# A change to a kernel

A Trainium2 kernel in raw Bass. Each change is traced through the code before it is run; then its result is given, and at the end why.

## The inputs

From the reference program:

~~~python
kernel_name = 'mk_xattn_ffn_d2_seqx_r8_d4d31c'
~~~

The reference program's inputs, by name, type and shape:

~~~text
x: float32 [16, 128, 128]
ctx_1024: float32 [16, 128, 128]
L0_xattn_Wq: float32 [128, 8]
L0_xattn_bq: float32 [8]
L0_xattn_Wout: float32 [128, 128]
L0_xattn_bout: float32 [128]
L0_ffn_fc1_A: float32 [32, 128, 64]
L0_ffn_fc1_B: float32 [32, 64, 512]
L0_ffn_fc2_A: float32 [32, 512, 64]
L0_ffn_fc2_B: float32 [32, 64, 128]
L0_ffn_fc1_logits: float32 [32]
L0_ffn_fc2_logits: float32 [32]
L1_xattn_Wq: float32 [128, 128]
L1_xattn_bq: float32 [128]
L1_xattn_Wk: float32 [128, 128]
L1_xattn_bk: float32 [128]
L1_xattn_Wv: float32 [128, 128]
L1_xattn_bv: float32 [128]
L1_xattn_Wo: float32 [128, 128]
L1_xattn_bo: float32 [128]
L1_ffn_w_r1: float32 [128, 32]
L1_ffn_b_r1: float32 [32]
L1_ffn_w_r2: float32 [32, 8]
L1_ffn_b_r2: float32 [8]
L1_ffn_w_h1: float32 [128, 32]
L1_ffn_b_h1: float32 [32]
L1_ffn_w_h2: float32 [32, 1]
L1_ffn_b_h2: float32 [1]
L1_ffn_expert_w1: float32 [8, 256, 64]
L1_ffn_expert_b1: float32 [8, 64]
L1_ffn_expert_w2: float32 [8, 64, 384]
L1_ffn_expert_b2: float32 [8, 384]
L1_ffn_w_s1: float32 [256, 64]
L1_ffn_b_s1: float32 [64]
L1_ffn_w_s2: float32 [64, 384]
L1_ffn_b_s2: float32 [384]
L1_ffn_shared_weight: float32 []
L1_ffn_w_f1: float32 [128, 256]
L1_ffn_b_f1: float32 [256]
L1_ffn_w_f2: float32 [256, 128]
L1_ffn_b_f2: float32 [128]
L1_ffn_integration_weight: float32 [128]
L1_ffn_mu: float32 [128]
~~~

## The kernel

This version passes the check below. Parts that the changes do not touch are left out, as marked.

~~~python
import numpy as np
import concourse.bass as bass
from concourse import mybir
from contextlib import ExitStack
B, S, D = 16, 128, 128
T = B * S
CH = 512
NCH = T // CH
BPC = CH // S
DH, HEADS = 8, 16
NF = S // 2 + 1
TOPK = int(2 * np.log(256))
PRIM, RANK, FF = 32, 64, 512
KC = PRIM * RANK // 128
FT = FF // 128
E, H, HT = 8, 64, 4
# ... lines 17 to 29 left out
PACK_B = [("ew1", 128, 2 * E * H), ("ws1", 128, 4 * H), ("wq", 128, D),
          ("wf1", 128, 2 * D), ("wh1", 128, 4 * 32), ("wh1f", 128, 32), ("bq", 128, 1),
          ("wr1", 128, 32), ("br1", 32, 1), ("wr2", 33, E), ("bh1", 128, 1),
          ("wh2", 128, 1), ("bh2", 128, 1), ("eb1", 128, HT), ("bs1", 128, 1), ("bf1", 128, 2),
          ("wf2", 128, 2 * D), ("bf2", 128, 1), ("iw", 128, 1), ("mu", 128, 1), ("sw", 128, 1),
          ("tile_expert", 128, HT), ("bias_expert", 128, 1), ("iota", 128, E), ("others", 128, 128),
          ("sel_e", 128, 3), ("bs2", 128, 3)]
PACK_C = [("ew2", 128, HT * 3 * D), ("ws2", 128, 3 * D), ("eb2", 128, 3 * D)]
# ... lines 38 to 43 left out
def build(nc, d_xtok, d_xT, d_ctxT, d_packA, d_packB, d_packC, d_a1, d_b1, d_a2, d_b2, d_out):
    F, BF, U32 = mybir.dt.float32, mybir.dt.bfloat16, mybir.dt.uint32
    FR = mybir.dt.float32r
# ... lines 47 to 52 left out
    with ctx:
        def sb(name, shape, dt=F):
            return ctx.enter_context(nc.sbuf_tensor(name, shape, dt))
        sems = {}
        def sem(name):
            if name not in sems:
                sems[name] = ctx.enter_context(nc.semaphore(name))
            return sems[name]
# ... lines 61 to 63 left out
        xT = sb("xT", [128, T])
        ctxT_at = (nc.sbuf_base + 31) // 32 * 32
        ctxT = sb("ctxT", [128, T])
# ... lines 67 to 70 left out
        a1_f = sb("a1", [128, KC * D])
        b2_at = (nc.sbuf_base + 31) // 32 * 32
        b2_f = sb("b2", [128, KC * D])
        a1 = a1_f[:, :].rearrange("p (k d) -> p k d", k=KC)
# ... lines 75 to 90 left out
        ps = ctx.enter_context(nc.psum_tensor("ps", [128, 8 * CH], F))
# ... lines 92 to 127 left out
        lrs = sb("lrs", [128, 2, BPC])
# ... lines 129 to 131 left out
        zT = zz[:, 2 * CH:4 * CH].rearrange("p (a n) -> p a n", a=2)
        hB = hB_f[:, :].rearrange("p (a f n) -> p a f n", a=2, f=FT)
        att = ring[:, 0:10 * CH].rearrange("p (w a n) -> p w a n", w=5, a=2)
        qT = att[:, 0]
        bqs = sb("bqs", [128, 1])
        bvo = sb("bvo", [128, 1])
        nmax = sb("nmax", [128, 2, BPC])
        nms = sb("nms", [128, 2, BPC])
        prob = att[:, 2].rearrange("p a (b k) -> p a b k", b=BPC)
        psum_ = sb("psum_", [128, 2, BPC])
        prec = sb("prec", [128, 2, BPC])
# ... lines 143 to 149 stand in the diff
        ident_h = nc.alloc_sbuf_tensor_at("ident_h", [128, 128], BF, offset=pA_at + 4 * (colA["sf"][1] // 8 * 8))
        rt = sb("rt", [128, 7, B])
        pq_2 = sb("pq", [128, 2, 2 * BPC])
        sq_2 = sb("sq", [128, 2, 2 * BPC])
        swc = sb("swc", [128, 8])
        cf2 = sb("cf2", [128, 2, B])
        minus_1 = sb("minus_1", [128, 2 * BPC])
        IDX0 = 14 * CH
        idx = ring[:, IDX0:IDX0 + T].bitcast(BF).rearrange("p (c a n) -> p c a n", c=NCH, a=2)
        m72 = xtok_f[:, 0:T // 2].bitcast(BF)
        cb = hB_f[:, :].rearrange("p (c a n) -> p c a n", c=NCH, a=2)
# ... lines 161 to 164 left out
        brem = ctxT[:, 2 * CH:2 * CH + 6 * D]
# ... lines 166 to 168 left out
        vT = a1_f
        hid_f = sb("hid", [128, HT * CH])
        hid = hid_f[:, :].rearrange("p (f n) -> p f n", f=HT)
        hs = wz[:, 2 * CH:3 * CH]
        hsh = sb("hsh", [128, 2, CH], FR)
        hm = (wz[:, 0:2 * CH].rearrange("p (k n) -> p k n", k=2),
              ring[:, IDX0 + T:IDX0 + T + 2 * CH].rearrange("p (k n) -> p k n", k=2))
        hm_even_at = (nc.sbuf_base + 31) // 32 * 32
        hm_even = sb("hm_even", [128, 2, NT, CH], FR)
        packC = nc.alloc_sbuf_tensor_at("packC", [128, nC], F, offset=hm_even_at)[:, :]
        def C(name):
            r, at, n = colC[name]
            return packC[0:r, at:at + n]
        last_w = nc.alloc_sbuf_tensor_at("last_w", [128, 6 * CH], F, offset=hm_even_at)[:, :]\
            .rearrange("p (a k n) -> p a k n", a=2, k=3)
        hm_odd = nc.alloc_sbuf_tensor_at("hm_odd", [128, 2, NT, CH], FR, offset=ring_at)
        ew2_hi = sb("ew2_hi", [128, HT * 3 * D], FR)
# ... lines 186 to 191 stand in the diff
        w1x_hi = placed("w1x_hi", W1C, b2_at)
        w1x_lo = placed("w1x_lo", W1C, pB_at + 4 * colB["ew1"][1])
        x_hi, x_lo = (placed(n, CH, xtok_at + 4 * (2 + i) * CH) for i, n in enumerate(("x_hi", "x_lo")))
        wf1_hi = placed("wf1_hi", 2 * D, b2_at + 4 * (W1C + CH))
        wf1_lo = placed("wf1_lo", 2 * D, pA_at + 4 * (nA - 2 * D))
        wh1_hi = sb("wh1_hi", [128, 128], FR)[:, :]
        wh1_lo = placed("wh1_lo", 128, pB_at + 4 * colB["wh1"][1])
        wh2s = sb("wh2s", [128, 1], FR)
        xn_hi, xn_lo = placed("xn_hi", CH, ctxT_at + 4 * 3 * CH), placed("xn_lo", CH, zz_at + 4 * 2 * CH)
        h1s = placed("h1s", CH, kv_at + 4 * 7 * CH)
        v_hi, v_lo = placed("v_hi", CH, b2_at + 4 * W1C), placed("v_lo", CH, pA_at)
# ... lines 203 to 205 left out
        al = ctxT[:, 0:3 * CH].rearrange("p (k n) -> p k n", k=3)
# ... lines 207 to 209 left out
        rr = ctxT[:, 3 * CH:4 * CH]
        res = xT
        def ck(c):
            return slice(c * CH, (c + 1) * CH)
        ident = A("ident")
        block = ctx.enter_context(nc.Block())
        def hid_bank(s, j):
            if s <= 1:
                return bank[((2, 3), (7, 6))[s][order(s).index(j) % 2]]
            return bank[(6, 7)[j % 2]]
        def order(s):
# ... lines 221 to 228 stand in the diff
            return bank[2 + g % 2][:, 0:VB * VK].rearrange("p (b n) -> p b n", b=VB)
        STEPS = ITER * NCH
        ALPHA, BETA, GATE = 0, 1, 2
        def parts(s):
            return (BETA, GATE) if s < NCH else (BETA, ALPHA, GATE)
        def group(s, i):
            return 2 * s + i if s < NCH else 2 * NCH + 3 * (s - NCH) + i
        def group_of(s, part):
            return group(s, parts(s).index(part))
        def owner(n):
            s = next(r for r in range(STEPS) if n < group(r, len(parts(r))))
            return s, parts(s)[n - group(s, 0)]
        LAST = group(STEPS - 1, 2)
        def group_ps(n):
            at = (n + 1) % 2 * 3 * CH
            return ps[:, at:at + 3 * CH].rearrange("p (k n) -> p k n", k=3)
        HC = CH // 2
        def cut(i):
            return slice(i * HC, (i + 1) * HC)
        def refined(engine, n):
# ... lines 249 to 254 stand in the diff
            for which, c in (("att", t - 1), ("ffn", t + 2), ("rt", t - 2)):
                if 0 <= c < NCH:
                    LN[which, c] = len(LN)
        @block.sync
        def _(sp):
            for dst, src, name in ((pA[:, :], d_packA, "in_A"),
                                   (ctxT[:, 0:T // 2], d_ctxT[:, 0:T // 2], "in_ctx_0"),
                                   (ctxT[:, T // 2:T], d_ctxT[:, T // 2:T], "in_ctx_1"),
                                   (xtok[:, :, :], d_xtok, "in_xtok"), (xT[:, :], d_xT, "in_x"),
                                   (a1[:, :, :], d_a1, "in_a1")):
                sp.dma_start(dst, src).then_inc(sem(name), 16)
            for i in range(4):
                sp.dma_start(b1_piece(i), d_b1[:, i * KP:(i + 1) * KP, :]).then_inc(sem(f"in_b1_{i}"), 16)
            sp.dma_start(b2[:, :, :], d_b2).then_inc(sem("in_b2"), 16)
            for f in range(FT):
                if f:
                    sp.wait_ge(sem("w1_piece"), f)
# ... lines 272 to 277 stand in the diff
            for i in range(2):
                part = slice((NCH - 1) * CH + i * HC, (NCH - 1) * CH + (i + 1) * HC)
                sp.wait_ge(sem("res"), NCH + i)
                sp.dma_start(d_out[:, part], res[:, part]).then_inc(sem("out"), 16)
            sp.wait_ge(sem("out"), 16 * (NCH + 1))
        @block.gpsimd
        def _(pool):
            pool.memset(mhalf[:, :], -0.5).then_inc(sem("mhalf"), 1)
            pool.memset(ones[:, :], 1.0).then_inc(sem("ones"), 1)
            pool.memset(minus_1[:, :], -1.0).then_inc(sem("minus_1"), 1)
            pool.wait_ge(sem("mhalf"), 1)
            pool.wait_ge(sem("veps"), 1)
            pool.tensor_tensor(rstd[:, :], veps[:, :], mhalf[:, :], ALU.pow).then_inc(sem("rstd"), 1)
            pool.wait_ge(sem("rstd"), 1)
            pool.wait_ge(sem("v_ps"), VG)
            pool.wait_ge(sem("k_ps"), NCH)
            pool.memset(r1[32:33, :, :], 1.0).then_inc(sem("r1one"), 1)
            pool.wait_ge(sem("r1one"), 1)
            for n in range(3 * NCH):
                pool.wait_ge(sem("lve"), n + 1)
                pool.tensor_tensor(lrs[:, n % 2, :], lve[:, n % 2, :], mhalf[:, 0:BPC], ALU.pow)\
                    .then_inc(sem("lrs"), 1)
            pooled = [0]
            def link(ins):
                pooled[0] += 1
                ins.then_inc(sem("pool_chain"), 1)
                pool.wait_ge(sem("pool_chain"), pooled[0])
            def weigh(c):
                t = slice(c * BPC, (c + 2) * BPC)
                pq, sq = pq_2[:, :, :], sq_2[:, :, :]
                pool.wait_ge(sem("de"), c // 2 + 1)
                pool.wait_ge(sem("first"), c // 2 + 1)
                link(pool.tensor_scalar(pq[:, 1, :], rt[:, 6, t], 1.0, None, ALU.add))
                link(pool.tensor_tensor(pq[:, 0, :], pq[:, 1, :], minus_1[:, :], ALU.pow))
                link(pool.tensor_tensor(pq[:, 1, :], rt[:, 6, t], pq[:, 0, :], ALU.mult))
                link(pool.tensor_scalar(pq, pq, swc[:, 4:5], None, ALU.mult))
                link(pool.tensor_tensor(sq, pq, rt[:, 5, t].unsqueeze(1).to_broadcast([128, 2, 2 * BPC]), ALU.mult))
                link(pool.tensor_tensor(pq, pq, sq, ALU.subtract))
                for k in range(2):
                    pool.tensor_tensor(cf2[:, k, t], sq[:, k, :], pq[:, 1 - k, :], ALU.add)\
                        .then_inc(sem("cf2"), 1)
                pool.wait_ge(sem("cf2"), c + 2)
# ... lines 320 to 329 stand in the diff
            for i, n in enumerate(("log1", "log2")):
                act.activation(lg_e[:, i, :], A(n), ACT.Exp, bias=lg_n[:, i:i + 1],
                               accum_out=lg_n[:, 2 + i:3 + i]).then_inc(sem("lge"), 1)
            act.wait_ge(sem("cw_ps"), 1)
            act.activation(cw[:, :, :], bank[1][0:NF, 0:2 * D].rearrange("p (a d) -> p a d", a=2),
                           ACT.Copy).then_inc(sem("cw"), 1)
            act.wait_ge(sem("wvo_ps"), 1)
            act.activation(A("wv"), bank[6][:, 0:D], ACT.Copy).then_inc(sem("wvo"), 1)
            for g in range(VG):
                b0, nb = g * VB, min(VB, B - g * VB)
                act.wait_ge(sem("v_ps"), g + 1)
                act.wait_ge(sem("k8"), g + 1)
                act.activation(vtok[:, b0:b0 + nb, :], vk_bank(g)[:, 0:nb, 0:D], ACT.Copy)\
                    .then_inc(sem("v"), 1)
            for c in range(NCH):
                act.wait_ge(sem("k_ps"), c + 1)
                act.activation(kT[:, ck(c)], bank[6 + c % 2][:, :], ACT.Identity, bias=A("bk"))\
# ... lines 347 to 349 left out
            act.wait_ge(sem("w1_ps"), 1)
            act.activation(w1[:, :], bank[6][:, :], ACT.Copy).then_inc(sem("w1"), 1)
            act.wait_ge(sem("y_ps"), 1)
            act.activation(yb[:, :], bank[4][:, 0:128], ACT.Identity, bias=A("bout")).then_inc(sem("yb"), 1)
            def ln_evac(which, c, dst):
                act.wait_ge(sem("zt_ps"), LN[which, c] + 1)
                act.activation(dst, bank[6][:, :], ACT.Copy).then_inc(sem("z"), 1)
# ... lines 357 to 371 left out
            def q_evac(c):
# ... lines 373 to 377 left out
                act.activation(qT[:, c % 2, :], bank[5][:, :], ACT.Identity, bias=bqs[:, 0:1], scale=SCALE)\
# ... lines 379 to 387 left out
            def r1_gelu(c):
# ... lines 389 to 391 left out
                act.activation(r1[0:32, c % 2, :], router_bank(c)[0:32, :], ACT.Gelu, bias=W("br1"))\
                    .then_inc(sem("r1"), 1)
            def second_exp(c):
                act.wait_ge(sem("dl"), c // 2 + 1)
                t = slice(c * BPC, (c + 2) * BPC)
                act.activation(rt[:, 6, t], rt[:, 4, t], ACT.Exp).then_inc(sem("de"), 1)
            def expand_evac(c, ba, bb):
                for k in range(2):
                    act.wait_ge(sem("idx_ps"), 2 * c + k + 1)
                    act.activation(idx[:, c, k, :], bank[(ba, bb)[k]][:, :], ACT.Copy)\
                        .then_inc(sem("idx"), 1)
            def weights_evac(c, ba, bb):
                for k in range(2):
                    act.wait_ge(sem("c_ps"), 2 * c + k + 1)
                    act.activation(cb[:, c, k, :], bank[(ba, bb)[k]][:, :], ACT.Copy).then_inc(sem("cb"), 1)
            def hidden_gelus(s, tiles=range(HT + 1)):
                for j in tiles:
                    act.wait_ge(sem("hid_ps"), 5 * s + order(s).index(j) + 1)
                    if j == HT:
                        if s >= 1:
                            act.wait_ge(sem("hsl"), s)
                        act.activation(hs, hid_bank(s, HT), ACT.Gelu, bias=W("bs1")).then_inc(sem("hs"), 1)
                        if s >= 2:
                            act.wait_ge(sem("part_ps"), group(s - 1, 0))
                        act.activation(hsh[:, s % 2, :], hid_bank(s, HT), ACT.Gelu, bias=W("bs1"))\
                            .then_inc(sem("hsu"), 1)
                    else:
                        if s >= 1:
                            act.wait_ge(sem("hm") if j else sem("hlo"), (HT - 1) * (s - 1) + j if j else hlo_at(s - 1, 0))
                        if s == 0 and j == order(0)[0]:
                            act.wait_ge(sem("bp"), 1)
                            act.wait_ge(sem("ew2_lo"), 2)
                        if j == 0:
                            if s >= 2:
                                act.wait_ge(sem("part_ps"), group(s - 1, 0))
                            act.activation(masked(s)[:, 0, 0, :], hid_bank(s, 0), ACT.Gelu,
# ... lines 428 to 433 left out
            act.activation(ew2_hi[:, :], C("ew2"), ACT.Copy).then_inc(sem("ew2_hi"), 1)
            act.activation(ws2_hi[:, :], C("ws2"), ACT.Copy).then_inc(sem("ew2_hi"), 1)
            act.wait_ge(sem("w2_ps"), 1)
            act.activation(w2[:, :, :], bank[7][:, :].rearrange("p (a d) -> p a d", a=FT), ACT.Copy)\
# ... lines 438 to 440 left out
            for t in range(NCH):
# ... lines 442 to 453 left out
                    z_ffn(t + 2)
                if a:
                    exps(t - 1)
                if t == 1:
                    act.wait_ge(sem("in_B"), 16)
                    act.activation(swc[:, 0:1], W("sw"), ACT.Exp, scale=-1.0).then_inc(sem("swe"), 1)
                    act.activation(w1x_hi, pB[:, colB["ew1"][1]:colB["ew1"][1] + W1C], ACT.Copy)\
                        .then_inc(sem("w1x_hi"), 1)
                    act.activation(wf1_hi, W("wf1"), ACT.Copy).then_inc(sem("wf1_hi"), 1)
                    act.activation(wh1_hi, W("wh1"), ACT.Copy).then_inc(sem("wf1_hi"), 1)
                    act.activation(wh2s[:, :], W("wh2"), ACT.Copy).then_inc(sem("wf1_hi"), 1)
# ... lines 465 to 470 stand in the diff
            second_exp(0)
            expand_evac(0, 2, 3)
            hidden_gelus(0, (1, 2))
            ln_evac("rt", 2, xi[:, ck(2)])
            hidden_gelus(0, (0, 3))
            r1_gelu(2)
            hidden_gelus(0, (HT,))
            expand_evac(1, 3, 5)
            hidden_gelus(1, (1,))
            ln_evac("rt", 3, xi[:, ck(3)])
            hidden_gelus(1, (0,))
            r1_gelu(3)
            hidden_gelus(1, (2, 3, HT))
            def state_high(s):
                c = s % NCH
                act.wait_ge(sem("hid_ps"), 5 * s)
                if s >= NCH:
                    act.wait_ge(sem("xi"), c + 1)
                act.activation(x_hi, xi[:, ck(c)], ACT.Copy).then_inc(sem("xhi"), 1)
                if s >= NCH:
                    act.wait_ge(sem("v1"), c + 1)
                    act.activation(v_hi, vT[:, ck(c)], ACT.Copy).then_inc(sem("vhi"), 1)
# ... lines 493 to 506 left out
            def refine2(s):
# ... lines 508 to 510 left out
                act.activation(rr, bank[7], ACT.Identity, bias=bfi[:, 0:1], scale=iwh[:, 0:1])\
                    .then_inc(sem("rr"), 1)
                act.wait_ge(sem("h2_ps"), s + 1)
                act.activation(th, bank[6], ACT.Tanh, bias=bh2h[:, 0:1], scale=0.5)\
                    .then_inc(sem("th"), 1)
            def squashed(s, part):
# ... lines 517 to 519 left out
                if part == BETA:
                    if s >= NCH:
                        act.wait_ge(sem("xi"), s % NCH + 1)
                    else:
                        act.wait_ge(sem("z"), LN["rt", s] + 1)
                    act.activation(ne, xi[:, ck(s % NCH)], ACT.Identity, bias=W("mu"), scale=-1.0)\
                        .then_inc(sem("ne"), 1)
                act.wait_ge(sem("part_ps"), n + 1)
                out = (al, bg[:, 0], bg[:, 1])[part]
                f, scale, bias = (ACT.Softplus, 1.0, W("bs2", BETA, BETA + 1)) if part == BETA else \
                    (ACT.Tanh, 0.5, bs2h[:, part:part + 1])
                act.activation(out[:, 0], group_ps(n)[:, 0], f, scale=scale, bias=bias).then_inc(sem("squash"), 1)
                act.activation(out[:, 1:3], group_ps(n)[:, 1:3], f, scale=scale).then_inc(sem("squash"), 1)
            def last_gate():
                n = group_of(STEPS - 1, GATE)
                for k in range(2):
                    act.wait_ge(sem("stream_ps"), k + 1)
                    act.activation(bg[:, 1, k], group_ps(n)[:, k, :], ACT.Tanh, scale=0.5,
                                   bias=0.0 if k else bs2h[:, GATE:GATE + 1]).then_inc(sem("stream"), 1)
                act.wait_ge(sem("stream_ps"), 3)
                for i in range(2):
                    act.activation(bg[:, 1, 2, cut(i)], group_ps(n)[:, 2, cut(i)], ACT.Tanh, scale=0.5)\
# ... lines 542 to 552 left out
            def last_halt(i):
# ... lines 554 to 556 left out
                act.activation(th[:, cut(i)], bank[4 + i][:, 0:HC], ACT.Tanh, bias=bh2h[:, 0:1], scale=0.5)\
# ... lines 558 to 593 left out
        def _(dve):
# ... lines 595 to 600 left out
            for i, n in enumerate(("log1", "log2")):
# ... lines 602 to 622 left out
            for i in range(2):
                for half in range(2):
                    p = slice(64 * half, 64 * half + 64)
# ... lines 626 to 628 left out
            dve.wait_ge(sem("in_a1"), 16)
            dve.tensor_tensor(a1[:, :, :], a1[:, :, :], wcol[:, 0, :].unsqueeze(2).to_broadcast([128, KC, D]),
                              ALU.mult).then_inc(sem("a1s"), 1)
# ... lines 632 to 637 left out
            link(dve.tensor_tensor(qt[:, 1], qps, qt[:, 0], ALU.subtract))
# ... lines 639 to 646 left out
            for n, (i, j) in enumerate(((0, 0), (1, 1), (0, 1), (1, 0))):
                last = dve.tensor_tensor_reduce(out=junk[:, n, :], in0=fr[:, i, 0, :], in1=fr[:, j, 1, :],
                                                scale=1.0, scalar=0.0, op0=ALU.mult, op1=ALU.add,
# ... lines 650 to 652 left out
            dve.tensor_scalar(red[:, 4:5], red[:, 0:1], red[:, 1:2], A("a1"), ALU.add, ALU.mult)\
                .then_inc(sem("spec"), 1)
            dve.tensor_scalar(red[:, 5:6], red[:, 3:4], red[:, 2:3], A("a1"), ALU.subtract, ALU.mult)\
# ... lines 656 to 672 left out
            link(dve.tensor_tensor_reduce(out=ecor[:, 1, :], in0=ecor[:, 0, :], in1=junk[:, 4, :],
                                          scale=1.0, scalar=0.0, op0=ALU.mult, op1=ALU.add,
                                          accum_out=red[:, 7:8]))
            dve.reciprocal(red[:, 8:9], red[:, 7:8]).then_inc(sem("wspec"), 1)
            for n, name in enumerate(("cf", "sf")):
                dve.tensor_tensor_reduce(out=junk[:, n, :], in0=ecor[:, 1, :], in1=A(name),
                                         scale=1.0, scalar=0.0, op0=ALU.mult, op1=ALU.add,
# ... lines 680 to 689 left out
            dve.scalar_tensor_tensor(ab_f[:, 3, :], vs, wc, ab_f[:, 1, :], ALU.mult, ALU.subtract)\
# ... lines 691 to 696 left out
            for c in range(NCH):
                xv = xT[:, ck(c)].rearrange("p (b h c) -> p b h c", b=BPC, h=HEADS)
# ... lines 699 to 713 left out
            def ln_scale(which, c):
                n = LN[which, c]
                t = bank[n % 2]
                dve.wait_ge(sem("lrs"), n + 1)
                if n >= 2:
                    dve.wait_ge(sem("zt_ps"), n - 1)
                for j in range(BPC):
                    dve.tensor_scalar(ztok[:, n % 2, j, :], t[:, j * D:(j + 1) * D], lmv[:, n % 2, j, 0:1],
                                      lrs[:, n % 2, j:j + 1], ALU.subtract, ALU.mult)\
                        .then_inc(sem("ztok"), 1)
            def ffn_add(c):
                dve.wait_ge(sem("fo_ps"), c + 1)
                dve.tensor_tensor(xT[:, ck(c)], bank[4][:, :], xT[:, ck(c)], ALU.add)\
# ... lines 727 to 745 left out
            def att_add(c):
                dve.wait_ge(sem("o_ps"), c + 1)
                dve.scalar_tensor_tensor(xT[:, ck(c)], bank[7][:, :], bvo[:, 0:1], xT[:, ck(c)],
                                         ALU.add, ALU.add).then_inc(sem("x3"), 1)
            def logits(c):
                t = slice(c * BPC, (c + 1) * BPC)
# ... lines 752 to 754 left out
            def route(c):
                t = slice(c * BPC, (c + 2) * BPC)
# ... lines 757 to 768 left out
                dve.tensor_tensor(rt[:, 4, t], rt[:, 2, t], rt[:, 0, t], ALU.subtract).then_inc(sem("dl"), 1)
# ... lines 770 to 774 left out
                dve.tensor_tensor(rt[:, 5, t], rt[:, 1, t], rt[:, 3, t], ALU.is_lt).then_inc(sem("first"), 1)
            def slot_masks(c):
                dve.wait_ge(sem("idx"), 2 * c + 2)
                for k in range(2):
                    p = slice(64 * k, 64 * k + 64)
                    dve.tensor_scalar(m72[p, ck(c)], idx[p, c, k, :], W("bias_expert")[p], None, ALU.is_equal)\
                        .then_inc(sem("m72"), 1)
            def kept(s, j):
                c = s % NCH
                dve.wait_ge(sem("hid"), hid_at(s, j))
                if j == 1:
                    dve.wait_ge(sem("idx"), 2 * (c + 1))
# ... lines 787 to 811 stand in the diff
                c = s % NCH
                if s >= 1:
                    dve.wait_ge(sem("hid_ps"), 5 * s)
                if s < 2:
                    dve.tensor_copy(x_hi, xi[:, ck(c)]).then_inc(sem("xhi"), 1)
                dve.wait_ge(sem("xhi"), s + 1)
                dve.tensor_tensor(x_lo, xi[:, ck(c)], x_hi.bitcast(F), ALU.subtract).then_inc(sem("xlo"), 1)
                if s >= NCH:
# ... lines 820 to 838 stand in the diff
                dve.tensor_tensor(hsh[64:128, s % 2, :], hs[64:128, :], hsh[64:128, s % 2, :].bitcast(F),
                                  ALU.subtract).then_inc(sem("hsl"), 1)
            ln_stats("ffn", 0)
            ln_scale("ffn", 0)
            def consts():
                dve.wait_ge(sem("in_B"), 16)
                dve.tensor_scalar(bqs[:, :], W("bq"), SCALE, None, ALU.mult).then_inc(sem("bqs"), 1)
                dve.tensor_scalar(iwh[:, :], W("iw"), 0.5, None, ALU.mult).then_inc(sem("consts"), 1)
                dve.tensor_scalar(bfi[:, :], W("bf2"), W("iw"), 0.5, ALU.mult, ALU.mult).then_inc(sem("consts"), 1)
                dve.tensor_scalar(bh2h[:, :], W("bh2"), 0.5, None, ALU.mult).then_inc(sem("consts"), 1)
                dve.tensor_copy(others[:, :], W("others")).then_inc(sem("others"), 1)
                dve.tensor_copy(ident_h[:, :], ident).then_inc(sem("others"), 1)
# ... lines 851 to 857 left out
            def bias_parts():
# ... lines 859 to 861 left out
                link(dve.tensor_tensor(brem[:, 0:3 * D], bias, piece[:, 0, 0:3 * D], ALU.subtract))
                link(dve.tensor_copy(piece[:, 1, 0:3 * D], brem[:, 0:3 * D]))
                link(dve.tensor_tensor(brem[:, 3 * D:6 * D], brem[:, 0:3 * D], piece[:, 1, 0:3 * D],
                                       ALU.subtract))
# ... lines 866 to 869 left out
                dve.scalar_tensor_tensor(bp_e[:, :], piece[:, 2, 0:3 * D], W(sel, 2, 3), bp_e[:, :],
                                         ALU.mult, ALU.add).then_inc(sem("bp"), 1)
            def weights_low():
                dve.wait_ge(sem("ew2_hi"), 2)
                dve.tensor_tensor(ew2_lo[:, :], C("ew2"), ew2_hi[:, :].bitcast(F), ALU.subtract)\
                    .then_inc(sem("ew2_lo"), 1)
                dve.tensor_tensor(ws2_lo[:, :], C("ws2"), ws2_hi[:, :].bitcast(F), ALU.subtract)\
                    .then_inc(sem("ew2_lo"), 1)
# ... lines 878 to 882 left out
            for t in range(NCH):
# ... lines 884 to 899 left out
                if t == 2:
                    shared_share()
                    dve.wait_ge(sem("w1x_hi"), 1)
                    dve.tensor_tensor(w1x_lo, pB[:, colB["ew1"][1]:colB["ew1"][1] + W1C],
                                      w1x_hi.bitcast(F), ALU.subtract).then_inc(sem("w1x_lo"), 1)
                    dve.wait_ge(sem("wf1_hi"), 3)
                    dve.tensor_tensor(wf1_lo, W("wf1"), wf1_hi.bitcast(F), ALU.subtract).then_inc(sem("wf1_lo"), 1)
                    dve.tensor_tensor(wh1_lo, W("wh1"), wh1_hi.bitcast(F), ALU.subtract).then_inc(sem("wf1_lo"), 1)
                    dve.tensor_tensor(wh2s[64:96, :], W("wh2")[64:96, :], wh2s[64:96, :].bitcast(F),
                                      ALU.subtract).then_inc(sem("wf1_lo"), 1)
                if a:
                    att_pt(t - 1)
                if t == 3:
                    dve.wait_ge(sem("z"), LN["rt", 0] + 1)
                    state_split(0)
# ... lines 915 to 923 left out
            slot_masks(0)
            kept(0, 1)
            att_norm(3)
            lower(0, 1)
            kept(0, 2)
            att_pt(3)
            lower(0, 2)
# ... lines 931 to 933 left out
            state_split(1)
            ln_scale("rt", 3)
            slot_masks(1)
            lower(0, 0)
            kept(0, 3)
            lower(0, 3)
            shared_halves(0)
            kept(1, 1)
# ... lines 942 to 944 left out
            def last_factors():
                s, c = STEPS - 1, NCH - 1
                v = vT[:, ck(c)]
                def twice(a):
                    return a.unsqueeze(1).to_broadcast([128, 2, CH])
                dve.wait_ge(sem("part_ps"), group(s - 1, 2) + 1)
# ... lines 951 to 955 left out
            def stepped(s):
                c, it2 = s % NCH, s >= NCH
                x, v = xi[:, ck(c)], vT[:, ck(c)]
# ... lines 959 to 994 left out
            def last_stepped():
                s = STEPS - 1
                x, g = xi[:, ck(s % NCH)], bg[:, 1]
                for k in range(2):
                    dve.wait_ge(sem("stream"), k + 1)
                    link(dve.scalar_tensor_tensor(g[:, k], g[:, k], 1.0, al[:, k], ALU.add, ALU.mult))
                    link(dve.scalar_tensor_tensor(g[:, 0], g[:, k], 0.05, g[:, 0] if k else x, ALU.mult, ALU.add))
                dve.wait_ge(sem("h1_ps"), s)
                for i in range(2):
                    dve.wait_ge(sem("stream"), 3 + i)
                    link(dve.scalar_tensor_tensor(g[:, 2, cut(i)], g[:, 2, cut(i)], 1.0, al[:, 2, cut(i)],
                                                  ALU.add, ALU.mult))
                    dve.scalar_tensor_tensor(xn[:, cut(i)], g[:, 2, cut(i)], 0.05, g[:, 0, cut(i)],
                                             ALU.mult, ALU.add).then_inc(sem("xn"), 1)
            def last_refine():
                c = (NCH - 1) * CH
# ... lines 1011 to 1017 stand in the diff
                    link(dve.scalar_tensor_tensor(rr[:, cut(i)], bank[3 * (1 - i)][:, 0:HC], W("bf2"), th[:, cut(i)],
                                                  ALU.add, ALU.mult))
                    dve.tensor_tensor(res[:, out], xT[:, out], rr[:, cut(i)], ALU.add).then_inc(sem("res"), 1)
            def refine(s):
                c = s % NCH
                dve.wait_ge(sem("rr"), s + 1)
                dve.wait_ge(sem("th"), s + 1)
                link(dve.scalar_tensor_tensor(rr, th, 1.0, rr, ALU.add, ALU.mult))
# ... lines 1026 to 1032 stand in the diff
                if s >= 1:
                    refined(dve, s)
                dve.tensor_copy(xn_hi, xn).then_inc(sem("xnhi"), 1)
                dve.wait_ge(sem("xnhi"), s + 1)
                dve.tensor_tensor(xn_lo, xn, xn_hi.bitcast(F), ALU.subtract).then_inc(sem("xnlo"), 1)
            def halt_low(s):
                dve.wait_ge(sem("h1"), s + 1)
                dve.tensor_tensor(h1s[32:64, :], h1[32:64, :], h1s[32:64, :].bitcast(F), ALU.subtract)\
                    .then_inc(sem("h1lo"), 1)
            for s in range(STEPS):
                if s >= 1:
                    stepped(s - 1)
# ... lines 1045 to 1059 left out
        def _(pe):
            def mm(out, lhsT, rhs, start=True, stop=True):
                return pe.matmul(out, lhsT, rhs, start=start, stop=stop)
# ... lines 1063 to 1071 left out
            for g in range(VG):
# ... lines 1073 to 1077 left out
                for j in range(min(VB, B - g * VB)):
                    b = g * VB + j
                    last = mm(vk_bank(g)[:, j, :], ctxT[:, b * S:(b + 1) * S],
                              pA[:, colA["wv"][1]:colA["wv"][1] + VK])
                last.then_inc(sem("v_ps"), 1)
            for c in range(NCH):
# ... lines 1084 to 1087 left out
                mm(bank[6 + c % 2][:, :], A("wk"), ctxT[:, ck(c)]).then_inc(sem("k_ps"), 1)
            pe.wait_ge(sem("in_x"), 16)
            for b in range(B):
                last = mm(bank[0][:, b * DH:(b + 1) * DH], xT[:, b * S:(b + 1) * S], A("wq8"))
            last.then_inc(sem("q8_ps"), 1)
            def compose_w1(i):
# ... lines 1094 to 1097 left out
                last.then_inc(sem("w1_ps" if i == KC // KP - 1 else "w1_piece"), 1)
            pe.wait_ge(sem("a1s"), 1)
# ... lines 1100 to 1122 left out
            def ln_tok(which, c, ready):
# ... lines 1124 to 1127 left out
                for j in range(BPC):
                    t = c * BPC + j
                    last = pe.transpose(bank[n % 2][:, j * 128:(j + 1) * 128], xT[:, t * 128:(t + 1) * 128],
# ... lines 1131 to 1133 left out
            def busy(n, out):
                for _ in range(n):
                    pe.wait_ge(sem("ew2_hi"), 1)
                    mm(out, ew2_hi[:, 0:D], ew2_hi[:, 0:CH])
            def ln_zt(which, c):
# ... lines 1139 to 1143 left out
                busy(FILL.get((which, c), 0), bank[6])
# ... lines 1145 to 1192 left out
            def router1(c):
# ... lines 1194 to 1197 left out
                mm(router_bank(c)[0:32, :], W("wr1"), xi[:, ck(c)]).then_inc(sem("r1_ps"), 1)
            def router2(c):
                pe.wait_ge(sem("r1"), c + 1)
                for j in range(BPC):
                    last = mm(router_bank(c)[:, j * E:(j + 1) * E], r1[:, c % 2, j * 128:(j + 1) * 128], W("wr2"))
# ... lines 1203 to 1220 left out
            def hidden(s, tiles=range(HT + 1)):
# ... lines 1222 to 1226 left out
                for j in tiles:
                    o, wd = (j * 128, E * H) if j < HT else (2 * E * H, 2 * H)
                    at = order(s).index(j)
                    if at >= 2:
                        pe.wait_ge(sem("hid"), HT * s + at - 1)
# ... lines 1232 to 1242 left out
                    out, w = hid_bank(s, j), slice(o, o + 128)
                    if j == 0:
                        pe.wait_ge(sem("others"), 1)
                        pe.wait_ge(sem("m72"), 2 * (c + 1))
                        mm(out, others[:, :], m72[:, ck(c)], stop=False)
# ... lines 1248 to 1250 left out
                    if it2:
                        w = slice(o + wd, o + wd + 128)
# ... lines 1253 to 1270 left out
            for t in range(NCH):
# ... lines 1272 to 1274 left out
                if t == 2:
                    pe.wait_ge(sem("r1one"), 1)
# ... lines 1277 to 1322 left out
            hidden(0, (HT,))
            router2(2)
            ln_tok("rt", 3, "x3")
            pe.wait_ge(sem("hid"), HT)
            expand(1, 3, 5)
            pe.wait_ge(sem("bp"), 1)
            pe.wait_ge(sem("ew2_lo"), 2)
            def controls(s, part, before=None, between={}):
                c = s % NCH
                n = group_of(s, part)
                o = slice(part * D, (part + 1) * D)
                sh, lo, hi = (bank[3 * ((n + 1) % 2) + k] for k in range(3))
                top, bot = slice(0, 64), slice(64, 128)
                m = masked(s)
                h = hsh[:, s % 2, :]
                rows_last = part == BETA
                def weights(w, j):
                    return w[:, j * 3 * D + part * D:j * 3 * D + (part + 1) * D]
# ... lines 1341 to 1345 left out
                def row_tiles(first):
                    pe.wait_ge(sem("m72"), 2 * (c + 1))
                    pe.wait_ge(sem("hsl"), s + 1)
                    pe.wait_ge(sem("hlo"), hlo_at(s, 0))
                    w_hi, w_lo = weights(ew2_hi, 0), weights(ew2_lo, 0)
                    mm(lo, bp_e[top, o], m72[top, ck(c)], start=first, stop=False)
                    mm(hi, bp_e[bot, o], m72[bot, ck(c)], start=first, stop=False)
                    mm(lo, w_hi[top, :], m[top, 0, 0, :], start=False, stop=False)
                    mm(hi, w_hi[bot, :], m[bot, 0, 0, :], start=False, stop=False)
                    mm(lo, w_lo[top, :], m[top, 0, 0, :], start=False, stop=False)
                    mm(hi, w_lo[bot, :], m[bot, 0, 0, :], start=False, stop=False)
                    mm(lo, w_hi[top, :], m[top, 1, 0, :], start=False, stop=not first)
                    mm(hi, w_hi[bot, :], m[bot, 1, 0, :], start=False, stop=not first)
# ... lines 1359 to 1361 left out
                    pe.wait_ge(sem("lg"), 3)
                elif n == 1:
                    pe.wait_ge(sem("hsu"), 1)
                    pe.wait_ge(sem("lg"), 4)
                else:
                    pe.wait_ge(sem("squash"), 2 * (n - 1))
                if not rows_last:
                    row_tiles(True)
                    if before:
                        before()
                    shared(False)
                for i in (1, 3, 5, 2, 4, 6) if n == LAST else range(1, NT):
# ... lines 1374 to 1383 stand in the diff
                        last.then_inc(sem("stream_ps"), 1)
                if rows_last:
                    shared(True)
                    last = row_tiles(False)
                if n != LAST:
                    last.then_inc(sem("part_ps"), 1)
            def refine_a(s):
                pe.wait_ge(sem("wf1_lo"), 3)
                pe.wait_ge(sem("xnlo"), s + 1)
                for j in range(2):
                    w = slice(j * 128, (j + 1) * 128)
                    if s >= 1:
# ... lines 1396 to 1408 left out
            def refine_b(s):
                pe.wait_ge(sem("fhg"), 2 * s + 2)
                pe.wait_ge(sem("h1lo"), s + 1)
                if s + 3 < STEPS:
                    pe.wait_ge(sem("hid"), HT * (s + 4))
# ... lines 1414 to 1420 left out
            for s in range(STEPS):
# ... lines 1422 to 1425 left out
                if s == 0:
                    def next_hidden():
# ... lines 1428 to 1433 left out
                        hidden(1, (3, HT))
                    def weights_0():
                        pe.wait_ge(sem("hid"), 2 * HT)
# ... lines 1437 to 1444 left out
                def expand_3():
                    pe.wait_ge(sem("hid"), 3 * HT)
# ... lines 1447 to 1462 left out
                controls(s, BETA, between={1: {2: expand_3, 5: weights_1}, 2: {3: weights_2, 6: weights_3}}.get(s, {}))
# ... lines 1464 to 1468 left out
            for k in range(4):
                mm(bank[3], ew2_hi[:, 0:D], masked(STEPS - 1)[:, 0, 1, :])
            for i in range(2):
                pe.wait_ge(sem("xn"), STEPS + i)
                for k, w in enumerate((W("wh1f"), W("wf1", 0, 128), W("wf1", 128, 256))):
# ... lines 1474 to 1485 left out
def kernel(**inputs):
# ... lines 1487 to 1499 left out
    shape_only = {"cl": np.cos(ang).T, "sl": np.sin(ang).T, "cf": np.cos(ang), "sf": np.sin(ang),
# ... lines 1501 to 1504 left out
              "tile_expert": np.repeat(np.array(ORDER).reshape(HT, 2).T - E, H, axis=0),
# ... lines 1506 to 1519 left out
    parts.update(
# ... lines 1521 to 1531 left out
        ew2=x("expert_w2")[order].reshape(HT, 128, 3 * D).transpose(1, 0, 2).reshape(128, -1),
# ... lines 1533 to 1544 left out
    arrays = {
        "xtok": np.ascontiguousarray(g["x"].transpose(1, 0, 2)),
        "xT": np.ascontiguousarray(g["x"].transpose(2, 0, 1).reshape(D, T)),
        "ctxT": np.ascontiguousarray(g["ctx_1024"].transpose(2, 0, 1).reshape(D, T)),
# ... lines 1549 to 1563 left out
~~~

## The check

Each version is built for the chip and then run in the instruction-level simulator with its race detector on. The run must end, and the outputs must be finite and agree with the reference within bounds. A version can fail by a data race, a semaphore race, a deadlock, NaN or inf, wrong values, a read of memory that it has not written, or a refusal by the build. The simulator fills memory that was never written with NaN and refuses most reads of bytes that still belong to an earlier tile.

## Change 1, to the kernel above

~~~diff
--- before.py
+++ after.py
@@ -143,7 +143,7 @@
         pn = att[:, 3].rearrange("p a (b k) -> p a b k", b=BPC)
         pT = att[:, 4].rearrange("p a (b k) -> p a b k", b=BPC)
         xi = sb("xi", [128, T])
-        r1 = ctxT[0:33, 0:2 * CH].rearrange("p (a n) -> p a n", a=2)
+        r1 = a1_f[0:33, 0:2 * CH].rearrange("p (a n) -> p a n", a=2)
         lg = sb("lg", [128, B, E])
         eq_2 = sb("eq", [128, 2 * BPC, E])
         tif = sb("tif", [128, B, 2], BF)
@@ -186,6 +186,8 @@
         ew2_lo = sb("ew2_lo", [128, HT * 3 * D], FR)
         ws2_hi = sb("ws2_hi", [128, 3 * D], FR)
         ws2_lo = sb("ws2_lo", [128, 3 * D], FR)
+        ew2_neg, ew2_low_neg = (nc.alloc_sbuf_tensor_at(n, [128, 2 * 3 * D], FR, offset=ctxT_at + 4 * i * 6 * D)
+                                for i, n in enumerate(("ew2_neg", "ew2_low_neg")))
         W1C = 2 * E * H + 4 * H
         def placed(name, cols, at):
             return nc.alloc_sbuf_tensor_at(name, [128, cols], FR, offset=at)[:, :]
@@ -221,8 +223,20 @@
             return {0: (1, 2, 0, 3, HT), 1: (1, 0, 2, 3, HT)}.get(s, tuple(range(HT + 1)))
         def hid_at(s, j):
             return HT * s + order(s).index(j) + 1
+        MOVED = (1, 2, 3)
+        def lowered(s):
+            return {0: (1, 2, 0, 3), 1: (1, 0)}.get(s, (0, 1) if s in MOVED else (0, 1, 2, 3))
         def hlo_at(s, j):
-            return HT * s + ((3, 1, 2, 4)[j] if s == 0 else j + 1)
+            return sum(len(lowered(r)) for r in range(s)) + lowered(s).index(j) + 1
+        def hhi_at(s, j):
+            return (HT - 1) * s + {1: (2, 3, 1), 2: (2, 1, 3), 3: (2, 1, 3)}.get(s, (1, 2, 3)).index(j) + 1
+        def negated(s, j):
+            return s in MOVED and j >= 2
+        def low_ready(engine, s, j):
+            if negated(s, j):
+                engine.wait_ge(sem(f"hlo_{j}"), 16 * (MOVED.index(s) + 1))
+            else:
+                engine.wait_ge(sem("hlo"), hlo_at(s, j))
         def router_bank(c):
             return bank[1] if c == NCH - 1 else bank[4]
         def vk_bank(g):
@@ -249,6 +263,10 @@
             engine.wait_ge(sem("xi") if n <= NCH else sem("res"), n if n <= NCH else n - NCH)
         def masked(s):
             return hm_odd if s % 2 else hm_even
+        def high_of(s, j):
+            return masked(s)[:, 0, 2 * j - 1:2 * j + 1, :]
+        def low_of(s, j):
+            return masked(s)[:, 1, 2 * j - 1:2 * j + 1, :]
         SLOTS = NCH + 2
         LN = {("ffn", 0): 0, ("ffn", 1): 1}
         for t in range(SLOTS):
@@ -272,6 +290,10 @@
                 sp.dma_start(a2_piece(f), d_a2[:, :, f * 128:(f + 1) * 128]).then_inc(sem(f"in_a2_{f}"), 16)
             sp.dma_start(pB[:, :], d_packB).then_inc(sem("in_B"), 16)
             sp.dma_start(packC, d_packC).then_inc(sem("in_C"), 16)
+            for s in MOVED:
+                for j in (2, 3):
+                    sp.wait_ge(sem("hhi"), hhi_at(s, j))
+                    sp.dma_start(low_of(s, j).bitcast(F), high_of(s, j).bitcast(F)).then_inc(sem(f"low_{j}"), 16)
             for c in range(NCH - 1):
                 sp.wait_ge(sem("res"), c + 1)
                 sp.dma_start(d_out[:, ck(c)], res[:, ck(c)]).then_inc(sem("out"), 16)
@@ -320,10 +342,17 @@
             pool.wait_ge(sem("minus_1"), 1)
             pool.wait_ge(sem("share"), 1)
             weigh(0)
-            weigh(2)
+            for n, s in enumerate(MOVED):
+                for j in (2, 3):
+                    pool.wait_ge(sem(f"low_{j}"), 16 * (n + 1))
+                    pool.dma_start(low_of(s, j), hm[j % 2], accum_op=ALU.add).then_inc(sem(f"hlo_{j}"), 16)
+                if s == 1:
+                    weigh(2)
             for s in range(NCH):
                 pool.wait_ge(sem("xi"), s + 1)
-                pool.dma_start(xT[:, ck(s)], xi[:, ck(s)], accum_op=ALU.add).then_inc(sem(f"xsum_{s}"), 16)
+                if s:
+                    pool.wait_ge(sem("xsum"), 16 * s)
+                pool.dma_start(xT[:, ck(s)], xi[:, ck(s)], accum_op=ALU.add).then_inc(sem("xsum"), 16)
         @block.scalar
         def _(act):
             act.wait_ge(sem("lgn"), 2)
@@ -465,6 +494,12 @@
                 if q:
                     ln_evac("rt", t - 2, xi[:, ck(t - 2)])
                     r1_gelu(t - 2)
+                if t == 2:
+                    act.wait_ge(sem("bp"), 1)
+                    act.wait_ge(sem("ew2_lo"), 2)
+                    for out, w in ((ew2_neg, ew2_hi), (ew2_low_neg, ew2_lo)):
+                        act.activation(out[:, :], w[:, 2 * 3 * D:].bitcast(F), ACT.Copy, scale=-1.0)\
+                            .then_inc(sem("ew2_neg"), 1)
             z_att(3)
             q_evac(3)
             exps(3)
@@ -787,25 +822,30 @@
                 if j == 3:
                     dve.wait_ge(sem("hlo"), hlo_at(s, 1))
                 elif s >= 1:
-                    dve.wait_ge(sem("hlo"), HT * s - (j - 1))
+                    low_ready(dve, s - 1, 2 if j == 2 else 3)
                 dve.scalar_tensor_tensor(hm[j % 2], idx[:, c, :, :], W("tile_expert", j, j + 1),
                                          hid[:, j, :].unsqueeze(1).to_broadcast([128, 2, CH]),
                                          ALU.is_equal, ALU.mult).then_inc(sem("hm"), 1)
+            def high(s, j):
+                if s >= 2:
+                    dve.wait_ge(sem("part_ps"), group(s - 1, 0))
+                dve.wait_ge(sem("hm"), (HT - 1) * s + j)
+                if negated(s, j):
+                    dve.tensor_scalar(high_of(s, j), hm[j % 2], -1.0, None, ALU.mult).then_inc(sem("hhi"), 1)
+                else:
+                    dve.tensor_copy(high_of(s, j), hm[j % 2]).then_inc(sem("hhi"), 1)
             def lower(s, j):
-                out = masked(s)
-                if j == 0:
+                if j:
+                    high(s, j)
+                    dve.wait_ge(sem("hhi"), hhi_at(s, j))
+                    dve.tensor_tensor(low_of(s, j), hm[j % 2], high_of(s, j).bitcast(F), ALU.subtract)\
+                        .then_inc(sem("hlo"), 1)
+                else:
+                    if s >= 2:
+                        dve.wait_ge(sem("part_ps"), group(s - 1, 0))
                     dve.wait_ge(sem("hid"), hid_at(s, 0))
                     dve.wait_ge(sem("hhi_0"), s + 1)
-                    if s >= 2:
-                        dve.wait_ge(sem("part_ps"), group(s - 1, 0))
-                if j:
-                    i = slice(2 * j - 1, 2 * j + 1)
-                    dve.wait_ge(sem("hm"), (HT - 1) * s + j)
-                    dve.tensor_copy(out[:, 0, i, :], hm[j % 2]).then_inc(sem("hhi"), 1)
-                    dve.wait_ge(sem("hhi"), (HT - 1) * s + j)
-                    dve.tensor_tensor(out[:, 1, i, :], hm[j % 2], out[:, 0, i, :].bitcast(F), ALU.subtract)\
-                        .then_inc(sem("hlo"), 1)
-                else:
+                    out = masked(s)
                     dve.tensor_tensor(out[:, 1, 0, :], hid[:, 0, :], out[:, 0, 0, :].bitcast(F), ALU.subtract)\
                         .then_inc(sem("hlo"), 1)
             def state_split(s):
@@ -820,19 +860,35 @@
                     dve.wait_ge(sem("vhi"), c + 1)
                     dve.tensor_tensor(v_lo, vT[:, ck(c)], v_hi.bitcast(F), ALU.subtract).then_inc(sem("vlo"), 1)
             def hidden_masked(s, next_state):
-                if s >= 2:
-                    kept(s, 1)
+                if s == 1:
+                    kept(s, 2)
+                    high(s, 2)
+                    lower(s, 1)
+                    kept(s, 3)
+                    high(s, 3)
+                    lower(s, 0)
+                    state_split(s + 1)
+                    slot_masks(s + 1)
+                    shared_halves(s)
+                    return
+                kept(s, 1)
                 kept(s, 2)
+                if s in MOVED:
+                    high(s, 2)
                 if next_state:
                     state_split(s + 1)
                 lower(s, 0)
                 lower(s, 1)
                 kept(s, 3)
-                lower(s, 2)
+                if s in MOVED:
+                    high(s, 3)
+                else:
+                    lower(s, 2)
                 if s <= 2:
                     slot_masks(s + 1)
                 shared_halves(s)
-                lower(s, 3)
+                if s not in MOVED:
+                    lower(s, 3)
             def shared_halves(s):
                 dve.wait_ge(sem("hs"), s + 1)
                 dve.wait_ge(sem("hsu"), s + 1)
@@ -1011,7 +1067,7 @@
                 for i in range(2):
                     dve.wait_ge(sem("lth"), i + 1)
                     link(dve.tensor_scalar(th[:, cut(i)], th[:, cut(i)], 1.0, iwh[:, 0:1], ALU.add, ALU.mult))
-                dve.wait_ge(sem(f"xsum_{NCH - 1}"), 16)
+                dve.wait_ge(sem("xsum"), 16 * NCH)
                 for i in range(2):
                     out = slice(c + i * HC, c + (i + 1) * HC)
                     dve.wait_ge(sem("lf2_ps"), i + 1)
@@ -1026,7 +1082,7 @@
                 if s < NCH:
                     dve.tensor_tensor(xi[:, ck(c)], xi[:, ck(c)], rr, ALU.add).then_inc(sem("xi"), 1)
                 else:
-                    dve.wait_ge(sem(f"xsum_{c}"), 16)
+                    dve.wait_ge(sem("xsum"), 16 * (c + 1))
                     dve.tensor_tensor(res[:, ck(c)], xT[:, ck(c)], rr, ALU.add).then_inc(sem("res"), 1)
             def state_next_split(s):
                 dve.wait_ge(sem("xn"), s + 1)
@@ -1374,10 +1430,15 @@
                     j, k = TILES[i]
                     if i in between:
                         between[i]()
-                    pe.wait_ge(sem("hlo"), hlo_at(s, j))
+                    low_ready(pe, s, j)
                     out = hi if k else lo
-                    mm(out, weights(ew2_hi, j), m[:, 0, i, :], start=rows_last and j == 1, stop=False)
-                    mm(out, weights(ew2_lo, j), m[:, 0, i, :], start=False, stop=False)
+                    if negated(s, j):
+                        pe.wait_ge(sem("ew2_neg"), 2)
+                        w_hi, w_lo = weights(ew2_neg, j - 2), weights(ew2_low_neg, j - 2)
+                    else:
+                        w_hi, w_lo = weights(ew2_hi, j), weights(ew2_lo, j)
+                    mm(out, w_hi, m[:, 0, i, :], start=rows_last and j == 1, stop=False)
+                    mm(out, w_lo, m[:, 0, i, :], start=False, stop=False)
                     last = mm(out, weights(ew2_hi, j), m[:, 1, i, :], start=False,
                               stop=not rows_last and j == HT - 1)
                     if n == LAST and j == HT - 1:
~~~

### Trace

1. The hunks in order.
- `r1` moves from `ctxT[0:33, 0:2*CH]` to `a1_f[0:33, 0:2*CH]`, which is also `vT`.
- New FR tensors `ew2_neg`, `ew2_low_neg`, [128, 768] each, placed at `ctxT_at` and `ctxT_at + 3072`.
- `MOVED = (1, 2, 3)`, `lowered`, new `hlo_at`, `hhi_at`, `negated`, `low_ready` (semaphores `hlo_2`, `hlo_3`).
- Views `high_of`, `low_of` of `masked(s)`.
- SP: six SBUF-to-SBUF DMAs high to low, on `low_2`, `low_3`.
- Pool: six accumulating DMAs from `hm[j % 2]`, `weigh(2)` moved after s = 1, one `xsum` semaphore.
- ACT at t = 2: negated copies of `ew2_hi` and `ew2_lo`.
- DVE: `kept` wait, new `high`, `lower` split, new `hidden_masked` order, `xsum` waits.
- PE: `low_ready`, negated weights.

2. Arithmetic. For a negated tile, high = -round(hm). SP copies it into low, and Pool adds `hm`, so low = hm - round(hm). PE multiplies high by `ew2_neg` and `ew2_low_neg`, and low by `ew2_hi`. The signs cancel. `w[:, 2*3*D:]` holds tiles 2 and 3, and `weights(ew2_neg, j - 2)` indexes them as 0 and 1. The sums match the old ones.

3. Legality. SP's DMA has `.bitcast(F)` on both sides, so it is a plain copy. Pool's DMA writes an FR destination with `accum_op=ALU.add`. The Trainium skill, DMA: Bandwidth & Descriptors, says a float32r destination always casts and that cast and accumulate belong to GpSimd, which is the issuing engine here. It also warns that an accumulate must wait for earlier DMAs on the same bytes; `pool.wait_ge(sem(f"low_{j}"), 16*(n+1))` does that.

4. Order of `hlo` increments on DVE. Step 0 prints `lower(0,1)`, `(0,2)`, `(0,0)`, `(0,3)`: values 1 to 4, as `lowered(0)`. For s = 1 the code runs `lower(1,1)` then `lower(1,0)`: 5, 6, as `(1, 0)`. Steps 2 and 3 run 0 then 1: 7, 8 and 9, 10. Steps 4 onward run four each from 11. All agree with `hlo_at`.

5. Order of `hhi`. Step 0: j = 1, 2, 3 give 1, 2, 3. Step 1: `high(1,2)` 4, `lower(1,1)` 5... the code order is `high(1,2)`, `lower(1,1)`, `kept(1,3)`, `high(1,3)`, so j = 2 gives 4, j = 1 gives 5, j = 3 gives 6. The table says `1: (2, 3, 1)`: `hhi_at(1,2)` = 4, `hhi_at(1,3)` = 5, `hhi_at(1,1)` = 6. The last two disagree with the code. Steps 2 and 3 run 2, 1, 3, matching `(2, 1, 3)`: 7, 8, 9 and 10, 11, 12.

6. Follow the mismatch on DVE. In `lower(1, 1)`, `high(1, 1)` raises `hhi` to 5, then `dve.wait_ge(sem("hhi"), hhi_at(1, 1))` asks for 6. Only `high` increments `hhi`; ACT's j = 0 copy uses the separate `hhi_0`, as `lower` shows. The sixth increment is `high(1, 3)`, which stands later in DVE's own stream, behind this wait. Could step 1 have produced another increment earlier? The prologue prints `kept(1, 1)` for step 1 and no `lower(1, ...)`; lines 942 to 944 are left out, and the old `if s >= 2: kept(s, 1)` shows that only `kept(1,1)` was taken ahead. In the passing code the wait was `(HT-1)*s + j`, with one increment per `lower(s, j>0)`, so no other source fits the count. DVE stops at 5 for ever.

7. The same mismatch on SP. `sp.wait_ge(sem("hhi"), hhi_at(1, 3))` asks for 5, which `high(1, 1)` supplies. SP then copies `high_of(1, 3)`, slices 5:7 of `hm_odd[:, 0]`, before `high(1, 3)` has written them. `hm_odd` sits at `ring_at`, so those bytes hold earlier data written under `ring` (or nothing), and `hm_odd` has never been written there, as s = 1 is its first use. This read happens as soon as `hhi` reaches 5, before the run can be found stalled. Since DVE never reaches `high(1, 3)`, no competing write to those bytes follows, so the read does not pair with a later write as a race. It is a read of bytes that belong to another tensor. Pool then accumulates `hm[1]` into `low_of(1,3)`; `hm[1]` was written by `kept(1,1)`, ordered through `hhi` 5, and is only read by then.

8. Earlier candidates: the negated weights over `ctxT`. They cover columns 0 to 1536. `brem` is `ctxT[:, 1024:1792]`, closed by `act.wait_ge(sem("bp"), 1)`, whose increment ends `bias_parts`. The k and v matmuls that read `ctxT` precede it through ACT's waits on `v_ps` and `k_ps`. `r1` has left this range. When `bias_parts` and `weights_low` run on DVE is left out; if they came after work that depends on ACT's t = 3, the wait at t = 2 would stall earlier, and the printed lines do not decide it.

9. Later overlap: `al = ctxT[:, 0:3*CH]` covers exactly those 1536 columns. ALPHA first appears at s = 4, group 9, after `part_ps` 10, beyond the last negated use in group 7. `ne` and `bg` placements are left out. This lies past the stall in any case.

10. `r1` in `a1_f`. Pool's `memset(r1[32:33])` waits on `v_ps` 	VG and `k_ps` NCH only. `a1` is loaded by SP, scaled by DVE after `in_a1`, and read by `compose_w1` after `pe.wait_ge(sem("a1s"), 1)`, which PE issues after the k matmuls. Do those waits order the memset after them? `k_ps` 4 comes before `compose_w1` on PE. The other wait is `rstd`, behind `veps` from DVE. `veps` is produced in lines left out; if it follows the first `ln_stats`-type work on `xT` after `w1` it may cover `a1`, but nothing printed shows `veps` after `compose_w1`. The memset writes partition 32, columns 0 to 1023 of `a1_f`, which the DMA `in_a1` writes, the DVE scale reads and writes, and PE's `compose_w1` reads. The two printed waits were written for the old home in `ctxT`, whose readers are the v and k matmuls; the diff adds no wait on `w1_ps` or `a1s`.

11. Weighing step 10 further. `w1` feeds the FFN, which runs after `ln_stats("ffn", 0)`, and Pool serves `lve` only after the memset. `rstd` is needed far earlier, in the correlation stage, while `compose_w1` pieces fill PE gaps. For the memset to be ordered after the last `compose_w1` read, DVE would need a wait on a PE result issued after it before raising `veps`. The `cw_ps` matmuls and the spectrum follow `pe.wait_ge(sem("a1s"), 1)` in lines 1100 to 1122, where `compose_w1` pieces are interleaved, so `veps` may follow some pieces without following all. The printed waits leave the pair unordered.

12. `xsum`: each DMA waits for 16·s first, so one is in flight and the waits 16(c+1) are exact. `low_2` for s = 2 is issued after `hhi` 7, behind `kept(2,2)`, which waits `hlo_2` 16, so the previous copy is complete.

13. Ranking. The version is certain to fail at step 1: SP's premature read of `hm_odd`, then the DVE stall at `hhi` 6. Earlier in time stands the memset into `a1_f`, unordered on the printed lines against the PE reads of `a1`, but resting partly on where `veps` is raised. The stall is certain on every schedule; the premature read precedes it but is refused only if the aliasing is tracked; the `a1` race comes first if `veps` does not cover it. The forecast is failure, most likely by the hang on `hhi`.

Verdict before the run: it deadlocks (chance of passing: 3 in 100).

### Result

The version failed with a data race.

~~~text
RaceCondition: Single-core race (core 0)
WRITE(a1) without proper synchronization with prior op WRITE(a1) which is DVE instruction #48, but this WRITE is only synchronized with DVE instructions through #42.
Prior Instruction I-884 : DVE TensorTensor wait:S[in_a1]>=16 out=[dt.float32@a1_set:[[2048, 128], [1, 2048]]] in=[dt.float32@a1_set:[[2048, 128], [1, 2048]], dt.float32@wcol_set:[[32, 128], [1, 16], [0, 128]]] op=AluOpType.mult  update:S[a1s]++1
Current Instruction I-124 :  PL Memset wait:S[k_ps]>=4 out=[dt.float32@a1_set+65536:[[2048, 1], [1, 1024]]] mode=Const constant=1065353216  update:S[r1one]++1
  Fi
~~~

## Trying a fix

Step 10 found this: I-124 is the `r1[32:33]` memset; its `k_ps` 4 wait covers DVE only through #42, not `a1s` write #48. `w1_ps` 1 follows that write and, likely, every `compose_w1` read. Steps 5 to 7's `hhi_at` slip, j = 1 and 3 exchanged, is mended too.

~~~diff
--- before.py
+++ after.py
@@ -230,5 +230,5 @@
             return sum(len(lowered(r)) for r in range(s)) + lowered(s).index(j) + 1
         def hhi_at(s, j):
-            return (HT - 1) * s + {1: (2, 3, 1), 2: (2, 1, 3), 3: (2, 1, 3)}.get(s, (1, 2, 3)).index(j) + 1
+            return (HT - 1) * s + {1: (2, 1, 3), 2: (2, 1, 3), 3: (2, 1, 3)}.get(s, (1, 2, 3)).index(j) + 1
         def negated(s, j):
             return s in MOVED and j >= 2
@@ -314,4 +314,5 @@
             pool.wait_ge(sem("v_ps"), VG)
             pool.wait_ge(sem("k_ps"), NCH)
+            pool.wait_ge(sem("w1_ps"), 1)
             pool.memset(r1[32:33, :, :], 1.0).then_inc(sem("r1one"), 1)
             pool.wait_ge(sem("r1one"), 1)
~~~

The memset now follows PE's final use of `a1`, and through `a1s` the DVE write. ACT waits on `w1_ps` before `yb`, so the later Pool start likely closes no cycle. With `hhi_at(1, 1)` = 5 and `hhi_at(1, 3)` = 6, DVE proceeds and SP copies only a written tile. The main risks are left out: ACT's `bp` wait at t = 2 could stall, or another `ctxT` view could overlap the negated weights. Passing is more likely than not. Chance of passing: 66 in 100.

The patched version passed the check.

The check passes, so the memset's order on `a1` is cured. The wait holds the memset, and all that Pool does after it, until `w1_ps`; whether an earlier `w1_piece` count would be enough rests on left-out lines. The #42 in the message is the limit of all of the memset's order on DVE, which the try put down to the `k_ps` wait alone; Pool had also waited on `veps` from DVE. The forecast's flat "follows PE's final use of `a1`" rests on left-out `compose_w1` lines, and the risks it named did not appear. Neither hunk was run alone, so the pass does not show by itself that the `hhi_at` hunk was needed; no chip run was made.

## Why change 1 failed

A semaphore wait orders only what its increment follows. While `r1` lay in `ctxT`, the `v_ps` and `k_ps` waits guarded the memset against the v and k matmuls; for `a1` they carry nothing, since PE raises `k_ps` before `pe.wait_ge(sem("a1s"), 1)`. The rule is the Trainium skill's, Trainium Architecture — The Big Picture: engines synchronize only through semaphores.

For `hhi`, a wait's count has to follow the order in which the increments are issued; this second fault was read from the code and no run reported it.

A chip could be harmed, depending on timing (not run): an early memset loses the row of ones or corrupts partition 32 of `a1`.

The trace in hindsight. Step 10 found the place: "the diff adds no wait on `w1_ps` or `a1s`". Step 13 went wrong: it called the memset "Earlier in time", yet forecast "the hang on `hhi`". It left room for `veps` to order the memset, with no printed line for that. The memset comes before Pool's whole `lve` loop, long before `lower(1, 1)`.

Step 11 guessed that "`veps` may follow some pieces" of `compose_w1`, and step 10 that it "may cover `a1`". The message speaks against both: Pool's order on DVE ends before the scale of `a1`. Step 11 also placed the `cw_ps` matmuls after `pe.wait_ge(sem("a1s"), 1)`. No printed line shows that, and ACT's order likely speaks against it: ACT waits on `cw_ps` before it evacuates the k banks, and PE reuses those banks (`bank[6 + c % 2]`) above that wait. Steps 11 and 13 name PE's reads, which the printed waits leave unordered as well; the reported partner is DVE's write.

Steps 5 and 6 recount correctly: `lower(1, 1)` raises `hhi` to 5 and waits for 6. That stall and step 7's early copy were never reached; the patched version ran to the end without the mismatch.

To carry over. When a buffer is moved onto another tensor's bytes, check every write to it, an unchanged memset included, for a semaphore chain from the last writer and reader of the new host, since the old waits guarded the old host. Check also that the new host's next write is ordered after the last use of the moved buffer. An early unordered pair is reported before a stall that lies later in the run.
